# A change to a kernel

A Trainium2 kernel in raw Bass. Each change is traced through the code before it is run; then its result is given, and at the end why.

## The inputs

From the reference program:

~~~python
kernel_name = 'mk_decoder_postln_d1_seqx_r4_5dc5e0'
~~~

The reference program's inputs, by name, type and shape:

~~~text
x: float32 [4, 512, 256]
ctx_512: float32 [4, 512, 128]
L0_attn_emb_weight: float32 [32, 16]
L0_attn_qkv_w: float32 [3072, 256]
L0_attn_o_w: float32 [256, 1024]
L0_xattn_Wk: float32 [256, 256]
L0_xattn_bk: float32 [256]
L0_xattn_Wq: float32 [256, 256]
L0_xattn_bq: float32 [256]
L0_xattn_Wv: float32 [256, 256]
L0_xattn_bv: float32 [256]
L0_xattn_Wck: float32 [128, 256]
L0_xattn_bck: float32 [256]
L0_xattn_Wcq: float32 [256, 256]
L0_xattn_bcq: float32 [256]
L0_xattn_Wcv: float32 [128, 256]
L0_xattn_bcv: float32 [256]
L0_xattn_Wp: float32 [256, 256]
L0_xattn_bp: float32 [256]
L0_ffn_W1: float32 [256, 64]
L0_ffn_b1: float32 [64]
L0_ffn_W2: float32 [64, 8]
L0_ffn_b2: float32 [8]
L0_ffn_Wa: float32 [8, 256, 1024]
L0_ffn_Wb: float32 [8, 1024, 256]
~~~

## The kernel

This version passes the check below. Parts that the changes do not touch are left out, as marked.

~~~python
from contextlib import ExitStack
import numpy as np
import concourse.bass as bass
from concourse import mybir
from concourse.alu_op_type import AluOpType as ALU
ACT = mybir.ActivationFunctionType
AX = mybir.AxisListType
F32, F16, I32 = mybir.dt.float32, mybir.dt.float16, mybir.dt.int32
P = 128
B, S, C, CC = 4, 512, 256, 128
NT = S // P
KC = C // P
H1, D1 = 16, 64
PAIRS = H1 // 2
H2, D2 = 16, 16
G2 = 4
GROUPS = H2 // G2
CG = G2 * D2
# ... lines 19 to 25 left out
E, FF, RH, TOPK = 8, 1024, 64, 3
# ... lines 27 to 33 left out
SC2 = D2 ** -0.5
DMA = 16
def semaphores(nc, ctx, phase, names):
    return {n: ctx.enter_context(nc.semaphore(f"{phase}_{n}")) for n in names.split()}
class Normalise:
    def __init__(self, nc, ctx, name, x_acc):
        self.n = B * NT
        self.sm = semaphores(nc, ctx, name, "stats aggr small root even odd")
        self.mv, self.st, self.rs = (ctx.enter_context(nc.sbuf_tensor(f"{name}_{k}", shape, F32))
                                     for k, shape in (("mv", [P, self.n, 2]), ("st", [P, self.n, 6]), ("rs", [P, 4, self.n])))
        self.x = [x_acc[:, t * C:(t + 1) * C] for t in range(self.n)]
    def vector(self, dve):
        n, sm, mv, st, rs, x = self.n, self.sm, self.mv, self.st, self.rs, self.x
# ... lines 47 to 60 left out
        sm, rs, x = self.sm, self.rs, self.x
# ... lines 62 to 66 left out
    def ready(self, engine, b):
        engine.wait_ge(self.sm["even"], (b + 1) * NT // 2)
        engine.wait_ge(self.sm["odd"], (b + 1) * NT // 2)
class Transposed:
    def __init__(self, nc, ctx, name, banks, x_acc, ident, halves, totals=None):
        self.sm = semaphores(nc, ctx, name, "pe hi out total")
        self.banks, self.x_acc, self.ident, self.totals = banks, x_acc, ident, totals
        self.hi, self.lo = halves
        self.steps = [(b, k) for b in range(B) for k in range(KC)]
    def tensor(self, pe, ready, first=0, end=B):
        for n, (b, k) in list(enumerate(self.steps))[first * KC:end * KC]:
# ... lines 78 to 82 left out
            for t in range(NT):
                o = (b * NT + t) * C + k * P
                mm = pe.transpose(bank[:, t * P:(t + 1) * P], self.x_acc[:, o:o + P], self.ident[:, :])
# ... lines 86 to 99 left out
    def done(self, engine, end=B):
        engine.wait_ge(self.sm["out"], KC * end)
class LayerNorm:
    def __init__(self, nc, ctx, name, x_acc):
        self.sm = semaphores(nc, ctx, name, "stats aggr var root inv shift even odd")
# ... lines 105 to 107 left out
        self.x = [x_acc[:, t * C:(t + 1) * C] for t in range(n)]
    def statistics(self, dve, b):
        sm, own = self.sm, range(b * NT, (b + 1) * NT)
# ... lines 111 to 123 left out
        sm, own = self.sm, slice(b * NT, (b + 1) * NT)
# ... lines 125 to 129 left out
    def even(self, engine, b):
        engine.wait_ge(self.sm["shift"], b + 1)
        for t in range(b * NT, (b + 1) * NT, 2):
            engine.tensor_scalar(self.x[t], self.x[t], self.mv[:, t, 0:1], self.rs[:, 2, t:t + 1], ALU.subtract, ALU.mult
# ... lines 134 to 139 left out
    def ready(self, engine, done):
        engine.wait_ge(self.sm["even"], done * NT // 2)
        engine.wait_ge(self.sm["odd"], done * NT // 2)
QK_AT, CQ_AT, CK_AT = 0, KC * GROUPS * P, KC * GROUPS * P + KC * C
V_AT = CK_AT + C
W2 = V_AT + (KC + 1) * C
class Second:
    def __init__(self, nc, ctx, x_acc):
        self.norm = LayerNorm(nc, ctx, "n1", x_acc)
        self.whi, self.wlo, self.tri_q, self.identm, self.ident16, self.chi, self.clo = (
            ctx.enter_context(nc.sbuf_tensor(f"a2_{n}", shape, F16))
            for n, shape in (("whi", [P, W2]), ("wlo", [P, W2]), ("tri_q", [P, 2, P]), ("identm", [P, 2, P]),
                             ("ident16", [P, P]), ("chi", [P, B * S]), ("clo", [P, B * S])))
        self.sm = semaphores(nc, ctx, "a2", "pe_self act_self dve_self pe_cross act_cross dve_cross st_self st_cross moved")
# ... lines 154 to 159 stand in the diff
    steps = [s for wh, wl, xh, xl in parts for s in ((wh, xh), (wl, xh), (wh, xl))]
    for i, (w, x) in enumerate(steps):
        mm = pe.matmul(out, w, x, start=first and i == 0, stop=last and i == len(steps) - 1)
    return mm
def store_self(sp, second, halves2, u):
    row = 2 * S
    sp.dma_start(bass.AP(halves2.tensor, 2 * u * P * row, [[row, P], [P * row, 2], [1, S]]), second.nat
                 ).then_inc(second.sm["st_self"], DMA)
def store_cross(sp, second, halves2, c, halves):
    row = 2 * S
    for i in range(2):
# ... lines 171 to 187 stand in the diff
            return ctx.enter_context(nc.sbuf_tensor(f"a1_{n}", shape, dt))
        def bank(n):
            return ctx.enter_context(nc.psum_tensor(f"a1_{n}", [P, 512], F32))
        sm = semaphores(nc, ctx, "a1", "x0 x1 x2 x3 w0 w1 w2 w3 near0 near1 "
                                       "rt0 rt1 rt2 ld_id ld_bias st_pe st_ev st_r st_l st_f wo cst wsa wsb woa wob ones "
                                       "pe_a act_a act_v dve_a moved0 moved1 moved2 pe_b dve_b pe_rows act_rows pe_s dve_s act_s pool_p act_ps "
                                       "pool_lo pe_sum dve_r pe_o act_o dve_o pe_e0 pe_e1 dve_x act_x pool_x "
                                       "cst2 w2_in w2_hi w2_lo ld_ctx bias pe_br act_br dve_br dve_e1 dve_lo")
# ... lines 196 to 202 stand in the diff
        near = sb("near", [P, H1, REACH])
        rtile = sb("rtile", [P, 3, 2, BAND], F16)
        nat = [sb(f"nat{p}", [P, 4, S], F16) for p in range(2)]
# ... lines 206 to 216 left out
        a16 = [sb(f"a16{p}", [P, 2, S], F16) for p in range(2)]
        part = [sb(f"part{i}", [P, C]) for i in range(4)]
        bank_a, bank_o = bank("a"), bank("o")
        bank_s, bank_m, bank_e = ([bank(f"{n}{i}") for i in range(2)] for n in "sme")
# ... lines 221 to 226 left out
        CUTS, CUT = 8, 2 * W_UNIT
        w_cuts = [(n % KC, slice(n // KC * CUT, (n // KC + 1) * CUT)) for n in range(CUTS)]
        wst = [flat[:, n * CUT:(n + 1) * CUT] for n in range(CUTS)]
        turned = Transposed(nc, ctx, "t1", bank_e, x_acc, ident, (xhi, xlo))
# ... lines 231 to 233 left out
        craw = wost[:, :, :].rearrange("p a (t c) -> p (a t) c", c=CC)
        bank_br = [*bank_m, bank_a]
        UNITS = PAIRS * B
# ... lines 237 to 245 stand in the diff
        def sync(sp):
            def load_toeplitz(u):
                if u >= 3:
                    sp.wait_ge(sm["dve_b"], 8 * (u - 3) + 8)
                sp.dma_start(rtile[:, u % 3, :, :], bass.AP(lines16.tensor, 2 * (u % PAIRS) * LINE, [[1, P], [LINE, 2], [1, BAND]])
                             ).then_inc(sm[f"rt{u % 3}"], DMA)
            def load_near(pair):
                h = slice(2 * pair, 2 * pair + 2)
                sp.dma_start(near[:, h, :], bass.AP(lines32.tensor, 2 * pair * S + NEAR_AT, [[1, P], [S, 2], [1, REACH]])
                             ).then_inc(sm[f"near{pair % 2}"], DMA)
            def load_x(b):
                sp.dma_start(x_acc[:, b * NT * C:(b + 1) * NT * C].rearrange("p (t c) -> p t c", c=C),
                             io["x"][b:b + 1].rearrange("b (t p) c -> p (b t) c", p=P)).then_inc(sm[f"x{b}"], DMA)
# ... lines 259 to 275 stand in the diff
            load_w(1)
            sp.dma_start(emb, io["emb"]).then_inc(sm["ld_bias"], DMA)
            sp.dma_start(hot, io["buckets"]).then_inc(sm["ld_bias"], DMA)
            for c in range(3):
# ... lines 280 to 296 left out
            for u in range(UNITS):
                pair, c, n = u % PAIRS, u % 3, nat[u % 2]
                if u >= 3:
                    sp.wait_ge(sm["pe_s"], 8 * (u - 3) + 8)
                sp.dma_start(q2[c][D1 + 2:ROWS1, :, :], bass.AP(far_lines.tensor, 2 * pair * S, [[H1 * S, 2 * NT], [S, 2], [1, S]])
                             ).then_inc(moved[c], DMA)
                for i in range(2):
                    sp.wait_ge(sm["dve_a"], 2 * u + 1 + i)
                    for h in range(2):
                        hi, lo = n[h * D1:(h + 1) * D1, 2 * i, :], n[h * D1:(h + 1) * D1, 2 * i + 1, :]
                        if i == 0:
                            sp.dma_start(q1[c][0:D1, h, :], hi).then_inc(moved[c], DMA)
                            sp.dma_start(q1[c][D1:P, h, :], lo).then_inc(moved[c], DMA)
                            sp.dma_start(q2[c][0:D1, h, :], hi).then_inc(moved[c], DMA)
                        else:
                            sp.dma_start(k1[c][0:D1, h, :], hi).then_inc(moved[c], DMA)
                            sp.dma_start(k1[c][D1:P, h, :], hi).then_inc(moved[c], DMA)
                            sp.dma_start(k2[c][0:D1, h, :], lo).then_inc(moved[c], DMA)
# ... lines 315 to 318 left out
                if u + 1 < PAIRS:
                    load_near(u + 1)
                if u == 4:
                    for dst, name in ((second.tri_q[:, :, :], "tri_q"), (second.identm[:, :, :], "identm"),
                                      (second.ident16[:, :], "ident16"), (second.braw[:, :], "b2")):
                        sp.dma_start(dst, io[name]).then_inc(sm["cst2"], DMA)
                    sp.wait_ge(sm["wob"], 1)
                    sp.dma_start(w2_raw, io["w2"][:, W2_CUTS[0]]).then_inc(sm["w2_in"], DMA)
                if u == 8:
                    sp.wait_ge(sm["w2_lo"], 1)
                    sp.dma_start(w2_raw, io["w2"][:, W2_CUTS[1]]).then_inc(sm["w2_in"], DMA)
# ... lines 330 to 336 stand in the diff
            pe.wait_ge(sm["ld_id"], DMA)
            turned.tensor(pe, x_ready, 0, 1)
            pe.wait_ge(sm["ld_bias"], 2 * DMA)
            for i, to in enumerate((*bank_s, bank_a, *bank_m, *bank_s)):
# ... lines 341 to 344 left out
            def proj_qk(u, i):
                if i == 0:
                    pe.wait_ge(sm["wsb"], min(2 * (u % PAIRS // 2) + 2 if u < PAIRS else CUTS, CUTS))
# ... lines 348 to 353 left out
                    turned.done(pe, u // PAIRS + 1)
                else:
                    pe.wait_ge(sm["dve_a"], 2 * u + 1)
                o, xs = u % PAIRS * W_UNIT + i * P, slice(u // PAIRS * S, (u // PAIRS + 1) * S)
                steps = [(w, x, k) for k in range(KC) for w, x in ((whi, xhi), (wlo, xhi), (whi, xlo))]
                for n, (w, x, k) in enumerate(steps):
                    mm = pe.matmul(bank_a[:, :], w[:, k, o:o + P], x[:, k, xs], start=n == 0, stop=n == len(steps) - 1)
                mm.then_inc(sm["pe_a"], 1)
            def proj_v(u):
                pe.wait_ge(sm["dve_a"], 2 * u + 2)
                o = u % PAIRS * W_UNIT + 2 * P
                for t in range(NT):
                    tok = slice(u // PAIRS * S + t * P, u // PAIRS * S + (t + 1) * P)
                    steps = [(x, w, k) for k in range(KC) for x, w in ((xhi, whi), (xhi, wlo), (xlo, whi))]
                    for n, (x, w, k) in enumerate(steps):
                        mm = pe.matmul(bank_a[:, t * P:(t + 1) * P], x[:, k, tok], w[:, k, o:o + P], start=n == 0,
                                       stop=n == len(steps) - 1)
                mm.then_inc(sm["pe_a"], 1)
# ... lines 372 to 390 left out
            def score(u, j):
                kb, h = divmod(j, 2)
                c, ks = u % 3, slice(kb * P, (kb + 1) * P)
                if j == 0:
                    pe.wait_ge(moved[c], MOVES * DMA * (u // 3 + 1))
# ... lines 396 to 398 left out
                if 8 * u + j > 1:
                    pe.wait_ge(sm["act_s"], 8 * u + j - 1)
                pe.matmul(bank_s[h][:, :], k1[c][:, h, ks], q1[c][:, h, ::-1], start=True, stop=False)
                pe.matmul(bank_s[h][:, :], k2[c][:, h, ks], q2[c][:, h, ::-1], start=False, stop=True).then_inc(sm["pe_s"], 1)
            def pv(u, kb):
                pe.wait_ge(sm["act_s"], 8 * u + 2 * kb + 2)
# ... lines 405 to 412 left out
            def sums(u):
                if u < UNITS - 1:
                    pe.wait_ge(sm["pool_lo"], 2 * u + 2)
                else:
                    pe.wait_ge(sm["dve_lo"], 2)
                if u == 0:
# ... lines 419 to 425 stand in the diff
                            n = h * NT + qb
                            mm = pe.matmul(bank_e[0][:, n:n + 1], psh[h][:, i, qb * P:(qb + 1) * P], ones[:, :], start=i == 0,
# ... lines 428 to 448 stand in the diff
                to = bank_br[e % 3]
                if e < 2:
                    pe.wait_ge(sm["dve_b"], 8 * UNITS)
                elif e == 2:
# ... lines 453 to 455 left out
                if e in TURN2:
                    norm.ready(pe, 1)
                    for n in range(NT):
                        o = n * C + (e - TURN2[0]) * P
                        mm = pe.transpose(to[:, n * P:(n + 1) * P], x_acc[:, o:o + P], ident[:, :])
                elif e == CONTEXT2:
# ... lines 462 to 464 left out
                elif e == KEYS2:
                    o = CK_AT
                    mm = product(pe, to[:, :], [(second.whi[:, o:o + P], second.wlo[:, o:o + P], second.chi[:, 0:S], second.clo[:, 0:S])])
                else:
                    pe.wait_ge(sm["dve_br"], TURN2[1] + 1)
                    at = [QK_AT + c * GROUPS * P if e == SELF2 else CQ_AT + c * C for c in range(KC)]
                    mm = product(pe, to[:, :], [(second.whi[:, o:o + P], second.wlo[:, o:o + P], xhi[:, c, 0:S], xlo[:, c, 0:S])
                                                for c, o in enumerate(at)])
# ... lines 473 to 502 left out
        def scalar(act):
            turned.scalar(act, 0, 1)
            def split_w(n):
                k, cut = w_cuts[n]
                act.wait_ge(sm[f"w{n // KC}"], KC * DMA)
                act.activation(whi[:, k, cut], wst[n], ACT.Copy, scale=WS).then_inc(sm["wsa"], 1)
# ... lines 509 to 511 left out
            def split_w2(n):
                act.wait_ge(sm["w2_in"], DMA * (n + 1))
                act.activation(second.whi[:, W2_CUTS[n]], w2_raw, ACT.Copy, scale=WS).then_inc(sm["w2_hi"], 1)
            def bridge(e):
                frm = bank_br[e % 3][:, :]
                act.wait_ge(sm["pe_br"], e + 1)
                if e in TURN2:
                    act.activation(xhi[:, e - TURN2[0], 0:S], frm, ACT.Copy).then_inc(sm["act_br"], 1)
                elif e == CONTEXT2:
                    act.activation(second.chi[:, 0:S], frm, ACT.Copy).then_inc(sm["act_br"], 1)
                else:
                    act.wait_ge(sm["pe_a"], 3 * UNITS)
                    to, o = {SELF2: (second.nat, 0), QUERIES2: (second.natc, GROUPS), KEYS2: (natk, GROUPS + GROUPS // 2)}[e]
# ... lines 525 to 527 left out
            for i, (to, frm) in enumerate(((line_r[:, 0:S], bank_s[0]), (line_r[:, S:], bank_s[1]), (line_near, bank_a))):
                act.wait_ge(sm["st_pe"], i + 1)
                act.activation(to, frm[0:H1, :], ACT.Copy).then_inc(sm["st_ev"], 1)
            for kb in range(NT):
                act.wait_ge(sm["st_pe"], kb + 4)
                act.activation(far_st[:, kb, 0, :], (*bank_m, *bank_s)[kb][0:H1, :], ACT.Copy).then_inc(sm["st_ev"], 1)
                act.wait_ge(sm["st_ev"], 2 * kb + 5)
            def evacuate(u, i):
                act.wait_ge(sm["pe_a"], 3 * u + 1 + i)
                if i == 0 and u > 1:
                    act.wait_ge(sm["pe_b"], 8 * u - 8)
                    act.wait_ge(moved[(u - 2) % 3], MOVES * DMA * ((u - 2) // 3 + 1))
                act.activation(nat[u % 2][:, 2 * i, :], bank_a[:, :], ACT.Copy).then_inc(sm["act_a"], 1)
            def store_v(u):
                act.wait_ge(sm["pe_a"], 3 * u + 3)
# ... lines 543 to 552 left out
            def exponential(u, j):
# ... lines 554 to 561 left out
                act.activation(pt[:, n % RING, ::-1], bank_s[j % 2][:, :], ACT.Exp, scale=SC1 / QS).then_inc(sm["act_s"], 1)
# ... lines 563 to 567 left out
            def high_o(u):
# ... lines 569 to 572 left out
                act.activation(a16[u % 2][:, 0, :], bank_o[:, :], ACT.Copy, scale=1 / WS).then_inc(sm["act_o"], 1)
            def weigh(u, qb):
# ... lines 575 to 579 left out
                act.activation(part[n % 4][:, :], bank_e[1][:, 0:C], ACT.Identity, scale=r[u % 2][:, 1, qb:qb + 1]
                               ).then_inc(sm["act_x"], 1)
            for t in range(SLOTS):
                for i in range(NT):
# ... lines 584 to 608 left out
                    if 0 <= t - 4 < LAST:
# ... lines 610 to 618 left out
        def vector(dve):
            turned.vector(dve, 0, 1)
            def split_w(n):
                k, cut = w_cuts[n]
                dve.wait_ge(sm["wsa"], n + 1)
                dve.scalar_tensor_tensor(wlo[:, k, cut], wst[n], WS, whi[:, k, cut], ALU.mult, ALU.subtract).then_inc(sm["wsb"], 1)
# ... lines 625 to 628 left out
            def split_w2(n):
                dve.wait_ge(sm["w2_hi"], n + 1)
                dve.scalar_tensor_tensor(second.wlo[:, W2_CUTS[n]], w2_raw, WS, second.whi[:, W2_CUTS[n]], ALU.mult, ALU.subtract
                                         ).then_inc(sm["w2_lo"], 1)
            def bridge(e):
                frm = bank_br[e % 3][:, :]
                dve.wait_ge(sm["act_br"], e + 1)
                if e in TURN2:
                    k = e - TURN2[0]
                    dve.tensor_tensor(xlo[:, k, 0:S], frm, xhi[:, k, 0:S], ALU.subtract).then_inc(sm["dve_br"], 1)
                elif e == CONTEXT2:
                    dve.tensor_tensor(second.clo[:, 0:S], frm, second.chi[:, 0:S], ALU.subtract).then_inc(sm["dve_br"], 1)
                else:
                    to, o = {SELF2: (second.nat, 0), QUERIES2: (second.natc, GROUPS), KEYS2: (natk, GROUPS + GROUPS // 2)}[e]
                    dve.scalar_tensor_tensor(to[:, 1, :], frm, second.bias[:, o:o + 1], to[:, 0, :], ALU.add, ALU.subtract
                                             ).then_inc(second.sm["dve_self" if e == SELF2 else "dve_cross"], 1)
# ... lines 645 to 649 left out
            for kb in range(NT):
                dve.wait_ge(sm["st_ev"], 2 * kb + 4)
                dve.tensor_tensor(far_st[:, kb, 1, :], (*bank_m, *bank_s)[kb][0:H1, :], far_st[:, kb, 0, :], ALU.subtract
# ... lines 653 to 668 left out
            def add_bias(u, j):
                kb, h = divmod(j, 2)
                first, end, at = near_columns(kb)
                if j == 0 and u < PAIRS:
                    dve.wait_ge(sm[f"near{u % 2}"], DMA * (u // 2 + 1))
                dve.wait_ge(sm["pe_s"], 8 * u + j + 1)
                dve.tensor_tensor(bank_s[h][:, first:end], bank_s[h][:, first:end],
                                  near[:, u % PAIRS * 2 + h, at:at + end - first], ALU.add).then_inc(sm["dve_s"], 1)
            def low_o(u):
                dve.wait_ge(sm["act_o"], u + 1)
                dve.scalar_tensor_tensor(a16[u % 2][:, 1, :], bank_o[:, :], 1 / WS, a16[u % 2][:, 0, :], ALU.mult, ALU.subtract
                                         ).then_inc(sm["dve_o"], 1)
            def invert(u):
                dve.wait_ge(sm["pe_sum"], u + 1)
                if u > 1:
                    dve.wait_ge(sm["act_x"], 4 * u - 4)
                dve.reciprocal(r[u % 2][:, :, :].rearrange("p h t -> p (h t)"), bank_e[0][:, 0:2 * NT]).then_inc(sm["dve_r"], 1)
            def add_out(u, qb):
                dve.wait_ge(sm["pe_e0"], 4 * u + qb + 1)
                dve.wait_ge(sm["dve_r"], u + 1)
                if u % PAIRS > 0 and u <= LAST:
                    dve.wait_ge(sm["pool_x"], 4 * u - 3 + qb)
# ... lines 691 to 702 stand in the diff
                    u = t - 2 if i > 0 else t - 3
                    if i == 2 and 0 <= t - 3 < UNITS:
                        low_o(t - 3)
# ... lines 706 to 740 left out
        def gpsimd(pool):
            pool.memset(ones[:, :], WS).then_inc(sm["ones"], 1)
            def add_exponentials(u, kb):
                for h in range(2):
                    n = 6 * u + 2 * (kb - 1) + h
                    pool.wait_ge(sm["act_s"], 8 * u + 2 * kb + h + 1)
# ... lines 747 to 755 left out
            def add_out(u, qb):
                n = 4 * u + qb
                pool.wait_ge(sm["act_x"], n + 1)
                pool.wait_ge(sm["dve_x"], n + 1)
                o = (u // PAIRS * NT + qb) * C
                pool.tensor_tensor(x_acc[:, o:o + C], x_acc[:, o:o + C], part[n % 4][:, :], ALU.add).then_inc(sm["pool_x"], 1)
            for t in range(SLOTS + 1):
                for i in range(NT):
                    u = t - 4 if i > 0 else t - 5
                    if 0 <= u < LAST:
# ... lines 766 to 779 left out
def attention_2(nc, io, x_acc, xhi, xlo, ident, second, y, wp, vb, added, halves2):
    with ExitStack() as ctx:
        def sb(n, shape, dt=F32):
            return ctx.enter_context(nc.sbuf_tensor(f"a2_{n}", shape, dt))
        def bank(n):
            return ctx.enter_context(nc.psum_tensor(f"a2_{n}", [P, 512], F32))
        sm = semaphores(nc, ctx, "a2", "pe_f act_f dve_f row pe_b dve_b dve_n pe_rows act_rows pe_s act_s pool_sel pe_o act_o pe_t dve_r "
# ... lines 787 to 789 left out
        whi, wlo, chi, clo, bias = second.whi, second.wlo, second.chi, second.clo, second.bias
# ... lines 791 to 793 left out
        q = [second.q0] + [sb(f"q{c}", [P, 2, 2, S], F16) for c in range(1, 3)]
        k = [second.k0] + [sb(f"k{c}", [P, 2, 2, S], F16) for c in range(1, 3)]
        v = [sb(f"v{b}", [P, 2 * NT, H2, D2 + 1]) for b in range(B)]
# ... lines 797 to 802 left out
        ys = [sb(f"ys{x}", [P, NT * G2, D2]) for x in range(2)]
        bank_m, bank_s = ([bank(f"{n}{i}") for i in range(3)] for n in "ms")
        bank_a, bank_o = bank("a"), bank("o")
        norm = second.norm
        UNITS = GROUPS * B
# ... lines 808 to 814 stand in the diff
        ROWS = ROW_M + 1
        def unit_at(n, first, steps=1):
            u, i = divmod(n - first, SLOT)
            return (u, i) if 0 <= u < UNITS and i < steps else (None, 0)
# ... lines 819 to 821 left out
        def fill_number(b, part):
            return 7 * b + part - 3
        def max_group(i):
            return i % 2, i // 4, i // 2 % 2
# ... lines 826 to 831 stand in the diff
            sp.dma_start(wp[:, :, :], io["wp"].rearrange("(k p) c -> p k c", p=P)).then_inc(sm["ld_out"], DMA)
            sp.dma_start(bvs[:, :, :], io["bvs"]).then_inc(sm["ld_out"], DMA)
            sp.dma_start(bp[:, :], bass.AP(io["bp"].tensor, 0, [[0, P], [1, C]])).then_inc(sm["ld_out"], DMA)
            for u in range(1, UNITS):
                if u % 2 == 0:
                    sp.wait_ge(sm["dve_cross"], u + 1)
                    store_cross(sp, second, halves2, u, natc)
                sp.wait_ge(sm["dve_self"], u + 1)
                store_self(sp, second, halves2, u)
                if u % 2 == 0:
                    sp.wait_ge(sm["dve_cross"], u + 2)
                    store_cross(sp, second, halves2, u + 1, natc)
                sp.wait_ge(sm["st_self"], DMA * (u + 1))
# ... lines 845 to 851 stand in the diff
                to = bank_s[n % 3]
                if n >= 3:
                    pe.wait_ge(sm["act_f"], n - 2)
                    if fill(n - 3)[1] < 3:
                        pe.wait_ge(sm["dve_f"], 3 * (fill(n - 3)[0] - 1) + fill(n - 3)[1] + 1)
                if part == 0:
                    for t in range(NT):
                        mm = pe.transpose(to[:, t * P:(t + 1) * P], craw[:, b * NT + t, :], ident[:, :])
                elif part < 3:
                    norm.ready(pe, b + 1)
                    for t in range(NT):
                        o = (b * NT + t) * C + (part - 1) * P
                        mm = pe.transpose(to[:, t * P:(t + 1) * P], x_acc[:, o:o + P], ident[:, :])
                else:
                    if b > 0:
                        pe.wait_ge(sm["dve_f"], 3 * b)
                    for t in range(2):
                        o = b * S + (2 * (part - 3) + t) % NT * P
                        tok = slice(o, o + P)
                        if part < 5:
                            parts = [(xhi[:, c, tok], xlo[:, c, tok], whi[:, V_AT + c * C:V_AT + (c + 1) * C],
                                      wlo[:, V_AT + c * C:V_AT + (c + 1) * C]) for c in range(KC)]
                        else:
                            parts = [(chi[:, tok], clo[:, tok], whi[:, V_AT + KC * C:], wlo[:, V_AT + KC * C:])]
                        mm = product(pe, to[:, t * C:(t + 1) * C], parts)
                mm.then_inc(sm["pe_f"], 1)
            def project_self(u, c):
                b, g = divmod(u, GROUPS)
                if c == 0:
                    if u > 3:
                        pe.wait_ge(sm["dve_y"], 2 * u - 7)
                    elif u > 1:
# ... lines 884 to 887 left out
                mm = product(pe, bank_a[:, :], [(whi[:, o:o + P], wlo[:, o:o + P], xhi[:, c, xs], xlo[:, c, xs])], c == 0, c == 1)
                if c == 1:
                    mm.then_inc(sm["pe_self"], 1)
            def project_cross(u, c):
# ... lines 892 to 905 left out
                mm = product(pe, bank_a[:, :], [(whi[:, o:o + P], wlo[:, o:o + P], *moving)], c == 0, last)
                if last:
                    mm.then_inc(sm["pe_cross"], 1)
            def maximum(u, i):
                x, qb, pair = max_group(i)
                keys, mm = (qb + 1) * P if x == 0 else S, [None, None]
                if i == 0:
                    pe.wait_ge(sm["moved"], MOVES * DMA * (u + 1))
# ... lines 914 to 938 left out
            def score(u, j):
                x, kb, h = j // 16, j // G2 % NT, j % G2
                o, first = h % 2 * FAR, kb * P if x == 0 else 0
                if j == 0:
                    pe.wait_ge(sm["row"], 2 * DMA * (u + 1))
                if 32 * u + j > 2:
                    pe.wait_ge(sm["act_s"], 32 * u + j - 2)
                else:
                    pe.wait_ge(sm["act_f"], FILLS)
                pe.matmul(bank_s[(32 * u + j) % 3][:, first:], k[u % 3][o:o + ROWS, h // 2, x, kb * P:(kb + 1) * P],
                          q[u % 3][o:o + ROWS, h // 2, x, first:], start=True, stop=True).then_inc(sm["pe_s"], 1)
            def pv(u, g):
# ... lines 951 to 959 left out
                else:
                    pe.wait_ge(sm["act_s"], 32 * u + G2 * g + G2)
                if kb == 0 and 2 * u + x > 0:
                    pe.wait_ge(sm["act_o"], 2 * u + x)
                for h in range(G2):
                    mm = pe.matmul(bank_o[h * 2 * D2:h * 2 * D2 + D2 + 1, first:], v[u // GROUPS][:, x * NT + kb, u % GROUPS * G2 + h, :],
                                   pt[g % 4][:, h, first:], start=kb == 0, stop=kb == NT - 1)
                mm.then_inc(sm["pe_o"], 1)
            def turn_back(u, x):
                pe.wait_ge(sm["act_o"], 2 * u + x + 1)
                if x == 0:
                    if u + 4 < UNITS:
                        pe.wait_ge(sm["dve_cross"], u + 5)
                    elif u + 1 < UNITS:
# ... lines 974 to 976 left out
                elif u + 4 < UNITS:
# ... lines 978 to 983 left out
            for n in CLOCK:
                u, i = unit_at(n, MAX, SLOT)
                if u is not None:
                    maximum(u, i)
                u, i = unit_at(n, SCORE, SLOT)
# ... lines 989 to 991 left out
                if 0 <= n - FILL < FILLS:
                    make(n - FILL)
# ... lines 994 to 1004 left out
                if u is not None:
                    rows(u)
                u, i = unit_at(n, VALUE, SLOT)
# ... lines 1008 to 1013 stand in the diff
                act.wait_ge(sm["pe_f"], n + 1)
                if part == 0:
                    act.activation(chi[:, xs], frm[:, :], ACT.Copy).then_inc(sm["act_f"], 1)
                elif part < 3:
                    act.activation(xhi[:, part - 1, xs], frm[:, :], ACT.Copy).then_inc(sm["act_f"], 1)
                else:
                    act.activation(v[b][:, 2 * (part - 3):2 * (part - 2), :, 0:D2],
                                   frm[:, :].rearrange("p (a h d) -> p a h d", a=2, h=H2), ACT.Copy, scale=1 / WS
                                   ).then_inc(sm["act_f"], 1)
            def high_self(u):
                act.wait_ge(sm["pe_self"], u)
                if u > 0:
                    act.wait_ge(sm["st_self"], DMA * u)
                act.activation(nat[:, 0, :], bank_a[:, :], ACT.Identity, bias=bias[:, u % GROUPS:u % GROUPS + 1]
                               ).then_inc(sm["act_self"], 1)
            def high_cross(u):
                act.wait_ge(sm["pe_cross"], u - 1)
                if u > 0:
                    act.wait_ge(sm["st_cross"], 2 * DMA * u)
                o = cross_bias(u)
                act.activation(natc[:, 0, :], bank_a[:, :], ACT.Identity, bias=bias[:, o:o + 1]).then_inc(sm["act_cross"], 1)
            def rows(u):
                act.wait_ge(sm["pe_rows"], u + 1)
                if u > 0:
                    act.wait_ge(sm["row"], 2 * DMA * u)
                act.activation(hr[:, :], bank_a[0:2 * G2, :], ACT.Copy).then_inc(sm["act_rows"], 1)
            def exponential(u, j):
# ... lines 1041 to 1045 left out
                act.activation(pt[g % 4][:, h, first:], bank_s[(32 * u + j) % 3][:, first:], ACT.Exp, scale=SC2 / QS
                               ).then_inc(sm["act_s"], 1)
# ... lines 1048 to 1052 left out
            for n in CLOCK:
# ... lines 1054 to 1057 left out
                u, i = unit_at(n, SCORE, SLOT)
# ... lines 1059 to 1061 left out
                if 0 <= n - FILL < FILLS:
                    make(n - FILL)
                if 0 < n - FILL < B:
                    norm.root(act, n - FILL)
                if 1 < n - FILL <= B:
                    norm.odd(act, n - FILL - 1)
# ... lines 1068 to 1076 left out
        def vector(dve):
            dve.memset(bank_o[:, :], 0.0).then_inc(sm["cleared"], 1)
            def make(n):
                b, part = fill(n)
                frm, xs = bank_s[n % 3], slice(b * S, (b + 1) * S)
                if part < 3:
                    hi, lo = (chi[:, xs], clo[:, xs]) if part == 0 else (xhi[:, part - 1, xs], xlo[:, part - 1, xs])
# ... lines 1084 to 1109 left out
            def weigh(u, x):
                back = bank_a[:, :].rearrange("p (a d) -> p a d", d=2 * D2)
                dve.wait_ge(sm["pe_t"], 2 * u + x + 1)
                dve.reciprocal(r[x][:, :], back[:, :, D2]).then_inc(sm["dve_r"], 1)
# ... lines 1114 to 1116 left out
                dve.tensor_tensor(ys[x][:, :, :], back[:, :, 0:D2], r[x][:, :].unsqueeze(2).to_broadcast([P, NT * G2, D2]),
                                  ALU.mult).then_inc(sm["dve_y"], 1)
            for n in CLOCK:
                u, i = unit_at(n, MAX, SLOT)
                if u is not None:
                    maximum(u, i)
                    if i == SLOT - 1:
                        negative(u)
                if 0 < n - FILL < B:
                    norm.statistics(dve, n - FILL)
                if 1 < n - FILL <= B:
                    norm.factors(dve, n - FILL - 1)
                if 0 <= n - FILL < FILLS:
                    make(n - FILL)
# ... lines 1131 to 1140 left out
        def gpsimd(pool):
            for b in range(1, B):
                norm.even(pool, b)
            for b in range(B):
                pool.memset(v[b][:, :, :, D2:], 1.0).then_inc(sm["fixed"], 1)
# ... lines 1146 to 1148 left out
            for b in range(B):
                if b > 0:
                    pool.wait_ge(sm["dve_f"], 3 * b)
                part = x_acc[:, b * NT * C:(b + 1) * NT * C].rearrange("p (t c) -> p t c", t=NT)
                pool.tensor_tensor(part, part, bp[:, :].unsqueeze(1).to_broadcast([P, NT, C]), ALU.add).then_inc(added, 1)
            def keep_past(u, kb):
                pool.wait_ge(sm["act_s"], 32 * u + G2 * kb + G2)
                block = pt[kb][:, :, kb * P:(kb + 1) * P]
                pool.affine_select(block, block, [[0, G2], [1, P]], ALU.is_ge, 0.0, 0, -1).then_inc(sm["pool_sel"], 1)
            def add_up(u):
# ... lines 1159 to 1161 left out
                pool.tensor_tensor(y[:, b * NT:(b + 1) * NT, o:o + CG], yt[0], yt[1], ALU.add).then_inc(sm["pool_y"], 1)
            def move_rows(u):
                pool.wait_ge(sm["act_rows"], u + 1)
                for h in range(2):
                    o = ROW_M + h * FAR
                    pool.dma_start(q[u % 3][o:o + 1, :, :, :].rearrange("p h x s -> p (h x s)"), hr[h * G2:(h + 1) * G2, :]
                                   ).then_inc(sm["row"], DMA)
# ... lines 1169 to 1184 left out
def output_2(nc, x_acc, ident, y, wp, vb, added):
    with ExitStack() as ctx:
        sm = semaphores(nc, ctx, "o2", "pe_t act_t pe_p dve_p")
# ... lines 1188 to 1190 left out
        def tensor(pe):
# ... lines 1192 to 1200 left out
            for b in range(B):
# ... lines 1202 to 1204 left out
                for i in range(2):
                    if 2 * b + i > 3:
                        pe.wait_ge(sm["dve_p"], 2 * b + i - 3)
                    for t in range(2):
                        tok = slice((2 * i + t) * P, (2 * i + t + 1) * P)
# ... lines 1210 to 1222 left out
        def vector(dve):
            for b in range(B):
                for i in range(2):
# ... lines 1226 to 1228 left out
                    dve.tensor_tensor(x_acc[:, o:o + 2 * C], pb[(2 * b + i) % 4][:, :, :].rearrange("p t c -> p (t c)"),
                                      x_acc[:, o:o + 2 * C], ALU.add).then_inc(sm["dve_p"], 1)
# ... lines 1231 to 1234 left out
def router(nc, io, x_acc, ident, halves, wbc, chosen):
    with ExitStack() as ctx:
        def sb(n, shape):
            return ctx.enter_context(nc.sbuf_tensor(f"rt_{n}", shape, F32))
        sm = semaphores(nc, ctx, "rt", "ld one pe act v twice")
# ... lines 1240 to 1247 left out
        bank = ctx.enter_context(nc.psum_tensor("rt_bank", [P, 512], F32))
# ... lines 1249 to 1256 left out
        def sync(sp):
            for dst, src in loads:
                sp.dma_start(dst, src).then_inc(sm["ld"], DMA)
# ... lines 1260 to 1274 left out
        def scalar(act):
# ... lines 1276 to 1284 left out
            act.activation(x_acc[:, :], x_acc[:, :], ACT.Copy, scale=2.0).then_inc(sm["twice"], 1)
# ... lines 1286 to 1330 left out
def experts(nc, io, x_acc, xhi, xlo, wbc, chosen, out):
    with ExitStack() as ctx:
        def sb(n, shape, dt=F32):
            return ctx.enter_context(nc.sbuf_tensor(f"ex_{n}", shape, dt))
        sm = semaphores(nc, ctx, "ex", "wa0 wa1 wa2 wb0 wb1 wb2 hi lo pe_up act_h hh hl pe_down acc "
                                       "stats aggr var root inv normed stored")
        arrived, arrived_b = [[sm[f"{w}{k}"] for k in range(TOPK)] for w in ("wa", "wb")]
        HALF = KC * FF
        raw = [sb(f"raw{k}", [P, 2 * HALF]) for k in range(TOPK)]
        whi = [sb(f"whi{k}", [P, 2 * HALF], F16) for k in range(TOPK)]
# ... lines 1341 to 1349 left out
        CUT = 2 * HALF // CUTS
        UNITS = B * TOPK
        SLOTS = UNITS + 3
        ROUNDS = FT + 3
        def sync(sp):
# ... lines 1355 to 1359 left out
            for u in range(UNITS):
# ... lines 1361 to 1366 left out
                sp.dma_start(raw[k][:, 0:HALF].rearrange("p (k f) -> p k f", k=KC),
                             io["Wa"][bass.ds(e, 1)].rearrange("e (k p) f -> p (e k) f", p=P)).then_inc(arrived[k], DMA)
                sp.dma_start(raw[k][:, HALF:].rearrange("p (k c) -> p k c", k=FT),
                             io["Wb"][bass.ds(e, 1)].rearrange("e (k p) c -> p (e k) c", p=P)).then_inc(arrived_b[k], DMA)
# ... lines 1371 to 1376 left out
        def tensor(pe):
# ... lines 1378 to 1388 left out
            def downward(u, t, part):
                k, tok = u % TOPK, slice(t * P, (t + 1) * P)
# ... lines 1391 to 1410 left out
        def scalar(act):
            def split(u, c):
                k, part = u % TOPK, slice(c * CUT, (c + 1) * CUT)
# ... lines 1414 to 1419 left out
                act.activation(whi[k][:, part], raw[k][:, part], ACT.Copy, scale=WS).then_inc(sm["hi"], 1)
# ... lines 1421 to 1447 left out
        def vector(dve):
            def split(u, c):
                k, part = u % TOPK, slice(c * CUT, (c + 1) * CUT)
# ... lines 1451 to 1500 left out
def decoder_layer(nc, io, out):
# ... lines 1502 to 1505 left out
    halves2 = nc.dram_tensor("halves2", (B * GROUPS, 2, P, 2 * S), F16, kind="Internal").ap()
    with ExitStack() as ctx:
        x_acc = ctx.enter_context(nc.sbuf_tensor("x_acc", [P, B * NT * C], F32))
# ... lines 1509 to 1545 left out
def layouts(inp):
# ... lines 1547 to 1567 left out
    pairs = {k: bs[k].T.reshape(GROUPS // 2, 2 * CG).T for k in ("bcq", "bck")}
# ... lines 1569 to 1597 left out
~~~

## The check

Each version is built for the chip and then run in the instruction-level simulator with its race detector on. The run must end, and the outputs must be finite and agree with the reference within bounds. A version can fail by a data race, a semaphore race, a deadlock, NaN or inf, wrong values, a read of memory that it has not written, or a refusal by the build. The simulator fills memory that was never written with NaN and refuses most reads of bytes that still belong to an earlier tile. The race detector takes semaphore waits and drains, with what follows from them, as order. Queue order serves between TensorE's matmuls and transposes, except in the row-tile case below; on another engine it does not order a compute instruction's write after an earlier compute instruction's read, whatever the distance. It also counts as data races, when nothing orders them, two engines on one PSUM bank and 32-partition quadrant, reads included; two matmuls from different row tiles of one tiling mode into one bank and quadrant; and two Pool instructions in which different Q7 cores both read or both write the same 16 partitions, the cores being counted from each operand's start partition. A wait on an engine's compute instruction covers its earlier compute instructions. Most reads of SBUF or PSUM bytes last written under another tensor's name are refused, padding included.

## Change 1, to the kernel above

~~~diff
--- before.py
+++ after.py
@@ -154,6 +154,7 @@
         self.wost = ctx.enter_context(nc.sbuf_tensor("a2_wost", [P, PAIRS, C], F32))
         self.early = ctx.enter_context(nc.sbuf_tensor("a2_early", [P, 12 * S], F16))
         self.nat, self.natc = (self.early[:, i * 2 * S:(i + 1) * 2 * S].rearrange("p (i s) -> p i s", i=2) for i in range(2))
+        self.natk = self.early[:, 8 * S:10 * S].rearrange("p (i s) -> p i s", i=2)
         self.q0, self.k0 = (self.early[:, i * 4 * S:(i + 1) * 4 * S].rearrange("p (h x s) -> p h x s", h=2, x=2) for i in (1, 2))
         self.braw, self.bias = (ctx.enter_context(nc.sbuf_tensor(f"a2_{n}", [P, 2 * GROUPS], F32)) for n in ("braw", "bias"))
 def product(pe, out, parts, first=True, last=True):
@@ -171,17 +172,25 @@
         at = 2 * (c // 2 * 2 + i) * P * row + c % 2 * CG * row + S
         sp.dma_start(bass.AP(halves2.tensor, at, [[row, CG], [P * row, 2], [1, S]]), halves[i * CG:(i + 1) * CG, :, :]
                      ).then_inc(second.sm["st_cross"], DMA)
-def move_heads(sp, second, halves2, u, q, k):
+def move_queries(engine, second, halves2, u, q):
     row = 2 * S
     part, pairs = P * row, 2 * row
     for i in range(2):
         o, at = i * P // 2, 2 * u * part + i * CG // 2 * row
-        qd, kd = (d[o:o + 3 * D2, :, :, :].rearrange("p h x s -> p (h x s)") for d in (q, k))
-        for dst, src in ((qd[0:2 * D2], bass.AP(halves2.tensor, at, [[pairs, D2], [part, 2], [1, pairs]])),
-                         (qd[2 * D2:], bass.AP(halves2.tensor, at, [[pairs, D2], [1, pairs]])),
-                         (kd[0:2 * D2], bass.AP(halves2.tensor, at + CG * row, [[pairs, D2], [0, 2], [1, pairs]])),
-                         (kd[2 * D2:], bass.AP(halves2.tensor, at + CG * row + part, [[pairs, D2], [1, pairs]]))):
-            sp.dma_start(dst, src).then_inc(second.sm["moved"], DMA)
+        qd = q[o:o + 3 * D2, :, :, :].rearrange("p h x s -> p (h x s)")
+        engine.dma_start(qd[0:2 * D2], bass.AP(halves2.tensor, at, [[pairs, D2], [part, 2], [1, pairs]])
+                         ).then_inc(second.sm["moved"], DMA)
+        engine.dma_start(qd[2 * D2:], bass.AP(halves2.tensor, at, [[pairs, D2], [1, pairs]])).then_inc(second.sm["moved"], DMA)
+def move_keys(engine, second, halves2, u, k):
+    row = 2 * S
+    part, pairs = P * row, 2 * row
+    for i in range(2):
+        o, at = i * P // 2, 2 * u * part + (CG + i * CG // 2) * row
+        kd = k[o:o + 3 * D2, :, :, :].rearrange("p h x s -> p (h x s)")
+        engine.dma_start(kd[0:2 * D2], bass.AP(halves2.tensor, at, [[pairs, D2], [0, 2], [1, pairs]])
+                         ).then_inc(second.sm["moved"], DMA)
+        engine.dma_start(kd[2 * D2:], bass.AP(halves2.tensor, at + part, [[pairs, D2], [1, pairs]])
+                         ).then_inc(second.sm["moved"], DMA)
 def attention_1(nc, io, x_acc, xhi, xlo, ident, second, lines32, lines16, far_lines, halves2):
     with ExitStack() as ctx:
         def sb(n, shape, dt=F32):
@@ -196,7 +205,7 @@
         moved = [sm[f"moved{c}"] for c in range(3)]
         W_UNIT, RING = 3 * P, 12
         whi, wlo = sb("whi", [P, KC, PAIRS * W_UNIT], F16), second.early[:, :].rearrange("p (k w) -> p k w", k=KC)
-        natk = whi[:, 0, 0:2 * S].rearrange("p (i s) -> p i s", i=2)
+        natk = second.natk
         wohi, wolo, wost = sb("wohi", [P, PAIRS, C], F16), sb("wolo", [P, PAIRS, C], F16), second.wost
         ones = sb("ones", [P, 1], F16)
         carrier = sb("carrier", [1, 4])
@@ -237,9 +246,11 @@
         SLOTS = UNITS + 4
         LAST = UNITS - 2
         MOVES = 13
-        CONTEXT2, TURN2, SELF2, QUERIES2, KEYS2 = 0, (1, 2), 3, 4, 5
+        TURN2, CONTEXT2, SELF2, QUERIES2, KEYS2 = (0, 1), 2, 3, 4, 5
+        def out_banks(u, qb):
+            return bank_s if u >= LAST and qb % 2 == 1 else bank_e
         def bridge_at(t, i):
-            return {(34, 0): (CONTEXT2,), (34, 3): TURN2, (35, 0): (SELF2,), (35, 1): (QUERIES2,), (35, 2): (KEYS2,)}.get((t, i), ())
+            return {(34, 3): (*TURN2, CONTEXT2), (35, 0): (SELF2,), (35, 1): (QUERIES2,), (35, 2): (KEYS2,)}.get((t, i), ())
         def near_columns(kb):
             first = S - 1 - (kb * P + P - 1 + FAR1 - 1)
             return max(first, 0), min(first + REACH, S), max(-first, 0)
@@ -259,17 +270,13 @@
             def load_w(n):
                 k, cut = w_cuts[n]
                 sp.dma_start(wst[n], io["qkv_wT"][k * P:(k + 1) * P, cut]).then_inc(sm[f"w{n // KC}"], DMA)
-            def store_and_move(sp):
+            def store_first(sp):
                 sp.wait_ge(second.sm["dve_self"], 1)
                 store_self(sp, second, halves2, 0)
                 sp.wait_ge(second.sm["dve_cross"], 1)
                 store_cross(sp, second, halves2, 0, second.natc)
                 sp.wait_ge(second.sm["dve_cross"], 2)
-                store_cross(sp, second, halves2, 1, natk)
-                sp.wait_ge(second.sm["st_self"], DMA)
-                sp.wait_ge(second.sm["st_cross"], 4 * DMA)
-                sp.wait_ge(sm["pe_a"], 3 * UNITS)
-                move_heads(sp, second, halves2, 0, second.q0, second.k0)
+                store_cross(sp, second, halves2, 1, second.natk)
             sp.dma_start(ident[:, :], io["ident"]).then_inc(sm["ld_id"], DMA)
             load_x(0)
             load_w(0)
@@ -330,7 +337,7 @@
                 if u == 12:
                     sp.wait_ge(sm["w2_lo"], 2)
                     sp.dma_start(craw, io["ctx"].rearrange("b (t p) c -> p (b t) c", p=P)).then_inc(sm["ld_ctx"], DMA)
-            store_and_move(sp)
+            store_first(sp)
         def x_ready(engine, b):
             engine.wait_ge(sm[f"x{b}"], DMA)
         def tensor(pe):
@@ -419,7 +426,7 @@
                     pe.wait_ge(sm["ones"], 1)
                     turned.done(pe)
                 else:
-                    pe.wait_ge(sm["dve_x"], 4 * u)
+                    pe.wait_ge(sm["dve_x"], 4 * u if u <= LAST else 4 * u - 1)
                 for h in range(2):
                     for qb in range(NT):
                         for i in range(2):
@@ -428,21 +435,25 @@
                                            stop=i == 1)
                 mm.then_inc(sm["pe_sum"], 1)
             def project_out(u, qb):
+                n = 4 * u + qb
                 if qb == 0:
                     pe.wait_ge(sm["dve_o"], u + 1)
                     if u == 0:
                         pe.wait_ge(sm["wob"], 1)
                     pe.wait_ge(sm["dve_r"], u + 1)
-                if 4 * u + qb > 0:
-                    pe.wait_ge(sm["dve_x"], 4 * u + qb)
-                    pe.wait_ge(sm["act_x"], min(4 * u + qb, 4 * LAST))
-                if 4 * u + qb > 4 * LAST:
-                    pe.wait_ge(sm["dve_e1"], 4 * u + qb - 4 * LAST)
+                if n == 4 * LAST + 1:
+                    pe.wait_ge(sm["act_s"], 8 * UNITS)
+                elif n > 4 * LAST + 1:
+                    pe.wait_ge(sm["dve_e1"], n - 1 - 4 * LAST)
+                elif n > 0:
+                    pe.wait_ge(sm["dve_x"], n)
+                    pe.wait_ge(sm["act_x"], n)
                 tok = slice(qb * P, (qb + 1) * P)
                 for n, (i, w) in enumerate(((0, wohi), (0, wolo), (1, wohi))):
                     for h in range(2):
                         hd = slice(h * D1, (h + 1) * D1)
-                        mm = pe.matmul(bank_e[h][:, 0:C], a16[u % 2][hd, i, tok], w[hd, u % PAIRS, :], start=n == 0, stop=n == 2)
+                        mm = pe.matmul(out_banks(u, qb)[h][:, 0:C], a16[u % 2][hd, i, tok], w[hd, u % PAIRS, :], start=n == 0,
+                                       stop=n == 2)
                         if n == 2:
                             mm.then_inc(sm[f"pe_e{h}"], 1)
             def bridge(e):
@@ -691,12 +702,12 @@
                 if u > LAST:
                     dve.wait_ge(sm["dve_e1"], 4 * (u - 1 - LAST) + qb + 1)
                 o = (u // PAIRS * NT + qb) * C
-                dve.scalar_tensor_tensor(x_acc[:, o:o + C], bank_e[0][:, 0:C], r[u % 2][:, 0, qb:qb + 1], x_acc[:, o:o + C],
+                dve.scalar_tensor_tensor(x_acc[:, o:o + C], out_banks(u, qb)[0][:, 0:C], r[u % 2][:, 0, qb:qb + 1], x_acc[:, o:o + C],
                                          ALU.mult, ALU.add).then_inc(sm["dve_x"], 1)
                 if u >= LAST:
                     dve.wait_ge(sm["pe_e1"], 4 * u + qb + 1)
                     dve.wait_ge(sm["dve_x"], 4 * u + qb + 1)
-                    dve.scalar_tensor_tensor(x_acc[:, o:o + C], bank_e[1][:, 0:C], r[u % 2][:, 1, qb:qb + 1], x_acc[:, o:o + C],
+                    dve.scalar_tensor_tensor(x_acc[:, o:o + C], out_banks(u, qb)[1][:, 0:C], r[u % 2][:, 1, qb:qb + 1], x_acc[:, o:o + C],
                                              ALU.mult, ALU.add).then_inc(sm["dve_e1"], 1)
             for t in range(SLOTS):
                 for i in range(NT):
@@ -808,7 +819,7 @@
         SLOT = 16
         CLOCK = range(SLOT // 2, SLOT * (UNITS + 4) + 1)
         CROSS, SELF, MAX, ROWS_AT, SCORE, VALUE, COPY, TURN, ADD = -12, -5, 16, 33, 38, 42, (49, 57), (56, 63), 64
-        FILL = SLOT // 2
+        FILL = 12
         FAR = P // 2
         MOVES = 8
         ROW_M = 3 * D2
@@ -826,6 +837,9 @@
         def cross_bias(u):
             return GROUPS + u % 2 * (GROUPS // 2) + u % GROUPS // 2
         def sync(sp):
+            sp.wait_ge(sm["st_self"], DMA)
+            sp.wait_ge(sm["st_cross"], 4 * DMA)
+            move_queries(sp, second, halves2, 0, q[0])
             for c in range(3):
                 sp.dma_start(k[c][ROW_M:FAR + ROWS:FAR, :, :, :].rearrange("p h x s -> p (h x s)"), io["select2"]
                              ).then_inc(sm["cst"], DMA)
@@ -845,7 +859,8 @@
                 sp.wait_ge(sm["st_cross"], 4 * DMA * (u // 2 + 1))
                 if u >= 3:
                     sp.wait_ge(sm["pe_s"], 32 * (u - 3) + 32)
-                move_heads(sp, second, halves2, u, q[u % 3], k[u % 3])
+                move_queries(sp, second, halves2, u, q[u % 3])
+                move_keys(sp, second, halves2, u, k[u % 3])
         def tensor(pe):
             def make(n):
                 b, part = fill(n)
@@ -1008,6 +1023,9 @@
                 if u is not None and i % 2 == 0:
                     pv(u, i // 2)
         def scalar(act):
+            act.wait_ge(sm["st_cross"], 4 * DMA)
+            act.wait_ge(sm["st_self"], DMA)
+            move_keys(act, second, halves2, 0, k[0])
             def make(n):
                 b, part = fill(n)
                 frm, xs = bank_s[n % 3], slice(b * S, (b + 1) * S)
~~~

### Trace

1. The hunks in order.
 - `Second`: new view `natk` = `early[:, 8*S:10*S]`.
 - `move_heads` splits into `move_queries` and `move_keys`, each with an `engine` argument; both increment `second.sm["moved"]`.
 - `attention_1`: `natk` leaves `whi` for `second.natk`.
 - Bridge numbers: `TURN2 = (0, 1)`, `CONTEXT2 = 2`; new `out_banks`; `bridge_at` puts the context at (34, 3).
 - `store_first` stores only: its waits on `st_self`, `st_cross` and `pe_a` go, with the move.
 - `sums` waits `dve_x` 4u-1 for u > LAST.
 - `project_out`: new waits, and `bank_s` for odd `qb` when u >= 30. `add_out` reads the same banks.
 - `FILL` goes from 8 to 12.
 - `attention_2`: SP moves unit 0's queries and ACT its keys; later units use both functions on SP.

2. `natk` bytes. `early` is 12·S wide: nat 0..2S, natc 2S..4S, q0 4S..8S, k0 8S..12S. So `natk` is the first half of k0, and also part of `wlo` (k=1). Does the bridge overwrite weights still in use? ACT waits `act.wait_ge(sm["pe_a"], 3 * UNITS)`, after the last projection, and DVE follows ACT through `act_br`. One tensor name, a2_early, covers all these views. This closes.

3. Does unit 0's key move overwrite `natk` while `store_cross(1)` reads it? ACT first waits `st_cross` 4·16 = 64. Two calls of `store_cross`, two DMAs each, make exactly 64, and SP waits for the same 64 before it issues any later store. The select2 load into k[0] follows SP's waits too. Closed.

4. The split preserves addresses. Old key source `at + CG*row` with `at = 2*u*part + i*CG//2*row` equals the new `2*u*part + (CG + i*CG//2)*row`; the `+ part` source also matches. There are 2 query and 2 key DMAs per half, 8 in all = MOVES. ACT may issue plain DMAs: the Trainium skill's page on DMA names SP and ACT as HWDGE issuers.

5. Bridges. KEYS2 (e=5) reads chi and clo with no printed wait on the context, which now comes third instead of first. SELF2 waits `dve_br >= TURN2[1] + 1` = 2, which covers only the turns. The e=5 product also reuses `bank_br[2]`, which the context used at e=2; a release of that bank by DVE would imply the clo write, but the lines around 453 that hold it are left out. Chi precedes clo through `act_br`. No fault is shown here.

6. `project_out`, LAST = 30, n = 4u+qb:
 - n=120: bank_e, waits dve_x 120 and act_x 120.
 - n=121: bank_s, waits act_s 256, so every exponential has read bank_s, after DVE's bias add.
 - n=122: bank_e, waits dve_e1 1, so both halves of n=120 were read.
 - n=123: bank_s, waits dve_e1 2.
 - n=124: dve_e1 3; n=127: dve_e1 6.
 
 Each bank pair is read before reuse. The inner loop reuses the name `n` only after the waits. The h=0 and h=1 row tiles write different banks.

7. `sums(31)` waits dve_x 123: n=122's bank_e[0] has been read, and n=123 lives in bank_s. `invert(31)` then feeds `dve_r` 32, which `project_out(31, 0)` awaits. Is act_s 256 reachable? It needs only unit 31's scores and their exponentials, which DVE's printed slot arithmetic (t-2, t-3) suggests are issued before `project_out(30, 1)`; the PE slot loop is left out. No cycle appears.

8. FILL = 12. Counting `fill_number`, there are 4 + 3·7 = 25 fills, at n = 12..36. `score(0, 0)` comes at 38 and waits `act_f` FILLS. `norm.odd(1)` comes at n=14, before make(5) at n=17 needs batch 1. `norm.factors(3)` at n=16 follows DVE's `maximum(0, 0)`, which needs only PE's own. No cycle here.

9. The `moved` semaphore. PE waits `moved >= 8*16*(u+1)`: 128 for unit 0, at n=16. Unit 0 now increments it by 64 from SP's queue and 64 from ACT's. Unit 1 adds 128 from SP. Can unit 1's moves go out before ACT's key moves land?
 SP's road to unit 1's moves is `dve_self` 2, `store_self`, `st_self` 32, `st_cross` 64. Neither `moved` nor `pe_s` is waited on, as `if u >= 3` excludes u=1.

10. What gives `dve_self` 2? It needs `project_self(1)`, at n = 16-5 = 11, then `high_self(1)` on ACT and DVE's low half. PE's first printed `moved` wait comes later, at n=16. `high_self(1)` waits `pe_self` and `st_self` only. It follows ACT's `move_keys` in program order, but that orders the issue of those DMAs, not their completion. The body of `elif u > 1` does not apply to u=1; the few lines after it are left out.

11. Does any printed line close this? Other units:
 - Moves(2) need `dve_cross` 4, from project_cross(3) at n=36, after maximum(1, 0) at 32 waited for 256.
 - Moves(3) need pe_s 32, whose last score is at n=53, after maximum(2, 0) at 48.
 
 Those are ordered through PE. Unit 1 has no such path. In the earlier version all of unit 0's and unit 1's moves came from SP's one queue, unit 0's a whole block earlier; now half come from a second issuer in the same block as unit 1's.

12. Consequence. SP's 64 for unit 0 plus 64 of unit 1's increments make 128 while ACT's four key DMAs are still in flight. PE's unit 0 wait can be met by the wrong increments, and it would then read an incomplete k[0]. The Trainium skill's DMA page warns of this case: two in-flight DMAs sharing a semaphore let a later one fill the count, and completion is not ordered across issuers.

13. Ranking. The bank_s projection, the natk overlap and the fill shift close on printed waits. The context wait, the fill shift and the slot order rest partly on omitted lines. The remaining fault is `moved`, shared by two queues with no completion order between ACT's unit 0 keys and SP's unit 1 moves. It should show first as a semaphore race at PE's wait for 128; the k[0] data race is its consequence. The doubt is an unseen wait near `project_self`, or the detector's treatment of these increments.

Verdict before the run: it fails with a semaphore race (chance of passing: 36 in 100).

### Result

The version failed with a semaphore race.

~~~text
SemaphoreRace: SP (I-11235) increments semaphore 116:a2_moved from 128 to 144 and is not ordered after PE (I-11510)'s wait for it >= 128, which can be met by Activation (I-15475) (incremented it to 32), SP (I-11222) (incremented it to 48), Activation (I-15476) (incremented it to 64), SP (I-11223) (incremented it to 80), Activation (I-15477) (incremented it to 96), SP (I-11224) (incremented it to 112), Activation (I-15478) (incremented it to 128) and also by SP (I-11222) (incremented it to 48), Activation (I-15476) (incremented it to 64), SP (I-11223) (incremented it to 80), Activation (I-15477) (incremented it to 96), SP (I-11224) (incremented it to 112), Activation (I-15478) (incremented it to 128) and this update: on hardware the wait may pass after either.
~~~

## Trying a fix

Steps 9 to 12 found this. The message's SP I-11235, taking `a2_moved` from 128 to 144, is unit 1's increment; PE I-11510 is unit 0's wait for 128; Activation I-15475 to I-15478 are `move_keys`. SP must wait for the earlier units' full count before `move_queries`.

~~~diff
--- before.py
+++ after.py
@@ -860,4 +860,5 @@
                 if u >= 3:
                     sp.wait_ge(sm["pe_s"], 32 * (u - 3) + 32)
+                sp.wait_ge(sm["moved"], MOVES * DMA * u)
                 move_queries(sp, second, halves2, u, q[u % 3])
                 move_keys(sp, second, halves2, u, k[u % 3])
~~~

Before unit 1 SP waits for 128, which is exactly unit 0's four query and four key DMAs, so unit 1's increments follow every increment that PE's wait counts. Unit 0's moves need only stores already issued, so the wait brings no cycle; for later units it asks for SP's own earlier moves. The remaining risk is a fault hidden behind this one, in the context bridge or the fill shift, which rest partly on left-out lines. Chance of passing: 77 in 100.

The patched version passed the check.

The run confirms that holding SP's unit 1 moves until `moved` reaches 128 clears the race, with no deadlock and no second fault behind it (the patched version was not run on a chip). It cures the fault. For u >= 2 the wait adds little: step 11 orders units 2 and 3 through PE, and the `pe_s` wait orders the later units in the same way. Given up: the overlap of unit 1's moves with unit 0's unfinished ones. The other hunks were not tested alone.

## Why change 1 failed

The rule that decides the case is the check's: for a wait for at least a count, an increment that the wait did not count, and that could help to meet it in place of a counted one, is safe only when it is ordered after the wait or after the increments that the wait counted. SP's unit 1 moves had neither order. Before the change, unit 0's moves came from SP alone in `attention_1`.

A chip could be harmed: PE could read an incomplete k[0]. The Trainium skill's DMA page reports stale reads where two in-flight DMAs share a semaphore. Not run on a chip.

The trace in hindsight. The trace's prediction of a semaphore race was right. Steps 9 to 12 decided it. The message shows the smallest case, one ACT key move replaced by one unit 1 move; step 12's case with all four missing belongs to the same fault.

Step 5 rested on left-out lines for the context bank and step 7 on the left-out PE slot loop; step 10 left the rest of `project_self` unseen. The patched version keeps all of these lines and adds only the wait, so steps 5 and 7 close for this check, and the message settles step 10.

To carry over. When one semaphore counts successive batches of DMAs, from one issuing engine or from several, and the wait for the first batch's count could be met with the next batch's increments in place of some of the first's, check that the next batch is issued only after the full count of the first has arrived, or after the wait for that count. A shared issuing engine does not by itself order the completions. Look first at the early units that a guard such as `if u >= 3` exempts.
